# A change to a kernel

A Trainium2 kernel in raw Bass. Each change is traced through the code before it is run; then its result is given, and at the end why.

## The inputs

From the reference program:

~~~python
kernel_name = 'mk_macaron_d2_jaxref_r8_be6ae6'
~~~

The reference program's inputs, by name, type and shape:

~~~text
L0_attn_x: float32 [16, 512, 128]
L0_attn_WQ: float32 [128, 128]
L0_attn_WK: float32 [128, 128]
L0_attn_WV: float32 [128, 128]
L0_ffn_Wg: float32 [128, 8]
L0_ffn_bg: float32 [8]
L0_ffn_W1: float32 [8, 128, 512]
L0_ffn_b1: float32 [8, 512]
L0_ffn_W2: float32 [8, 512, 128]
L0_ffn_b2: float32 [8, 128]
L1_attn_W_in: float32 [512, 128]
L1_attn_conv_w1: float32 [256, 4]
L1_attn_conv_b1: float32 [256]
L1_attn_conv_w2: float32 [256, 4]
L1_attn_conv_b2: float32 [256]
L1_attn_conv_gates: float32 [2]
L1_attn_W_x: float32 [96, 256]
L1_attn_W_dt: float32 [256, 64]
L1_attn_b_dt: float32 [256]
L1_attn_A_log: float32 [256, 16]
L1_attn_D_param: float32 [256]
L1_attn_W_out: float32 [128, 256]
L1_ffn_gate_w: float32 [128, 8]
L1_ffn_w1: float32 [8, 128, 512]
L1_ffn_b1: float32 [8, 512]
L1_ffn_w2: float32 [8, 512, 128]
L1_ffn_b2: float32 [8, 128]
L1_ffn_gamma: float32 [128]
L1_ffn_beta: float32 [128]
~~~

## The kernel

This version passes the check below. Parts that the changes do not touch are left out, as marked.

~~~python
import concourse.bass as bass
from concourse import mybir
from contextlib import ExitStack
F32 = mybir.dt.float32
BF16 = mybir.dt.bfloat16
I32 = mybir.dt.int32
U32 = mybir.dt.uint32
ALU = mybir.AluOpType
ACT = mybir.ActivationFunctionType
AX = mybir.AxisListType
P = 128
BATCH, SEQ, D = 16, 512, 128
TOKENS = BATCH * SEQ
TILES = TOKENS // P
SEQ_TILES = SEQ // P
EXPERTS, TOPK, HIDDEN = 8, 2, 512
FT = HIDDEN // P
BLOCK = 256
BANK = 512
RING = 4
# ... lines 21 to 24 left out
ROW = D + 1 + TOPK
# ... lines 26 to 33 left out
PACK = HIDDEN + FT * D + FT
EPS = 1e-5
NEG = -1e30
SCALE = D ** -0.5
INNER, STATES, RANK, TAPS = 256, 16, 64, 4
DT = INNER // P
PAD = 2 * (TAPS - 1)
class Chain:
    def __init__(self, eng, sem):
        self.eng, self.sem, self.n, self.base = eng, sem, 0, None
    def turn(self, i, per, turns):
        self.base, self.start, self.per, self.turns = i * per, self.n, per, turns
# ... lines 46 to 49 left out
    def link(self, ins):
        ins.then_inc(self.sem, 1)
        self.n += 1
        at = self.n
        yield
        self.eng.wait_ge(self.sem, at if self.base is None else self.base + at)
    def __call__(self, ins):
        straight(self.link(ins))
def straight(*parts):
    for part in parts:
        for _ in part:
            pass
def then(*parts):
    for part in parts:
        yield from part
def weave(*parts):
    parts = list(parts)
    while parts:
        for part in list(parts):
            if next(part, parts) is parts:
                parts.remove(part)
class Between:
    def __init__(self):
        self.parts = []
# ... lines 74 to 79 stand in the diff
                self.parts.remove(part)
    def finish(self):
        while self.parts:
            self.step()
class Core:
    pass
class Stage:
    def __init__(self, nc, name):
        self.nc, self.name, self.ctx, self.sems = nc, name, ExitStack(), []
    def sem(self, n):
        self.sems.append(self.nc.alloc_semaphore(f"{self.name}_{n}"))
# ... lines 91 to 104 left out
def rows_of(x, t, n=1):
    v = x[:, bass.ds(t, n), :]
    return v.rearrange("p a d -> p (a d)") if n == 1 else v
def sequences(eng, body, chain=None, links=0, steps=BATCH, tail=1):
    turns = (steps - 3 - tail) // 2
# ... lines 110 to 120 left out
class Norm:
    def __init__(self, st, k, name, double=False, tiles=SEQ_TILES, cut=None):
        self.k, self.w, self.cut = k, 2 if double else 1, cut or (lambda s: (s * tiles, tiles))
        self.asked, self.logged, self.rooted, self.begun = (st.sem(f"{name}_{n}") for n in ("asked", "logged", "rooted", "begun"))
        self.stats = st.sb(f"{name}_stats", [P, tiles, 6])
        self.scaled = st.sem(f"{name}_scaled")
        self.mean, self.odd, self.var, self.shift, self.back = (st.sb(f"{name}_{n}", [P, tiles]) for n in ("mean", "odd", "var", "shift", "back"))
        self.shifted, self.root, self.newton, self.rstd = (st.sb(f"{name}_{n}", [P, self.w, tiles]) for n in ("shifted", "root", "newton", "rstd"))
    def dve_stats(self, nc, chain, s):
        chain.eng.sem_inc(self.begun, 1)
        t0, T = self.cut(s)
        st, m, o, v, w = self.stats[:, 0:T, :], self.mean[:, 0:T], self.odd[:, 0:T], self.var[:, 0:T], self.shifted[:, :, 0:T]
# ... lines 133 to 139 left out
        yield from chain.link(nc.vector.scalar_tensor_tensor(out=o, in0=o, scalar=0.25, in1=o, op0=ALU.mult, op1=ALU.mult))
        yield from chain.link(nc.vector.scalar_tensor_tensor(out=v, in0=v, scalar=1.0 / D, in1=o, op0=ALU.mult, op1=ALU.add))
        last = nc.vector.tensor_scalar(w[:, 0, :], v, EPS, None, ALU.add)
# ... lines 143 to 145 left out
    def act_root(self, nc, act, s):
        T = self.cut(s)[1]
        act.wait_ge(self.asked, s + 1)
        nc.scalar.activation(self.root[:, :, 0:T], self.shifted[:, :, 0:T], ACT.Ln).then_inc(self.logged, 1)
        act.wait_ge(self.logged, s + 1)
        nc.scalar.activation(self.root[:, :, 0:T], self.root[:, :, 0:T], ACT.Exp, scale=-0.5).then_inc(self.rooted, 1)
    def dve_finish(self, nc, dve, chain, s):
        T = self.cut(s)[1]
        root, newton, shifted, rstd = (v[:, :, 0:T] for v in (self.root, self.newton, self.shifted, self.rstd))
        dve.wait_ge(self.rooted, s + 1)
        yield from chain.link(nc.vector.scalar_tensor_tensor(out=newton, in0=root, scalar=-0.5, in1=root, op0=ALU.mult, op1=ALU.mult))
        yield from chain.link(nc.vector.tensor_tensor(newton, newton, shifted, ALU.mult))
        yield from chain.link(nc.vector.scalar_tensor_tensor(out=rstd, in0=newton, scalar=1.5, in1=root, op0=ALU.add, op1=ALU.mult))
# ... lines 159 to 176 stand in the diff
        self.scattered = [st.sem(f"r_scattered{i}") for i in range(1 if self.whole else 2)]
        self.zeroed, self.tabled, self.counted = st.sem("r_zeroed"), st.sem("r_tabled"), st.sem("r_counted")
        self.xn = st.sb("r_xn", places + [ROW])
        self.xnT = st.sb("r_xnT", [P, T * P])
        self.L, self.prob, self.work = (st.sb(f"r_{n}", [P, T, EXPERTS]) for n in ("L", "prob", "work"))
        self.top, self.inv = st.sb("r_top", [P, T]), st.sb("r_inv", [P, T])
        self.pv = st.sb("r_pv", [P, 2, T])
        self.hot = st.sb("r_hot", [P, T, TOPK * EXPERTS])
        self.hot_bf = st.sb("r_hot_bf", [P, T, TOPK * EXPERTS], BF16)
        self.pos = st.sb("r_pos", [P, T, TOPK * EXPERTS])
        self.run = st.sb("r_run", [P, TOPK * EXPERTS])
# ... lines 188 to 205 stand in the diff
        yield from n.dve_finish(nc, dve, chain, s)
        last = n.dve_scales(nc, s)
        if not self.first:
            yield from chain.link(nc.vector.scalar_tensor_tensor(out=n.back[:, 0:T], in0=n.mean[:, 0:T], scalar=-0.5, in1=n.rstd[:, 0, 0:T], op0=ALU.mult, op1=ALU.mult))
            last = nc.vector.tensor_scalar(n.rstd[:, 0, 0:T], n.rstd[:, 0, 0:T], 0.5, 1.0, ALU.mult, ALU.add)
        last.then_inc(n.scaled, 1)
        self.free(dve, b, turn)
        nc.vector.tensor_scalar(self.rows(s, b)[:, :, D], k.token[:, bass.ds(t0, T)], 1.0, None, ALU.mult)
    def act_0(self, nc, act, s, b, turn):
        self.act_rows(nc, act, s, b, turn)
        if not self.first:
            self.act_back(nc, act, s)
    def act_rows(self, nc, act, s, b, turn):
        self.free(act, b, turn)
        self.norm.act_apply(nc, act, self.rows(s, b), s).then_inc(self.normed, 1)
    def act_back(self, nc, act, s):
        n = self.norm
        t0, T = self.cut(s)
# ... lines 224 to 226 left out
    def pe_1a(self, nc, pe, s, b):
        psT, xn = self.psT(b), self.rows(s, b)
        pe.wait_ge(self.normed, s + 1)
        for j in range(self.cut(s)[1]):
            last = nc.tensor.transpose(psT[:, j * P:(j + 1) * P], xn[:, j, 0:D], self.k.ident[:, :])
        last.then_inc(self.flipped, 1)
    def pe_1b(self, nc, pe, s, b):
        psL = self.psL(b)
        pe.wait_ge(self.turned, s + 1)
        for j in range(self.cut(s)[1]):
            last = nc.tensor.matmul(psL[:, j * EXPERTS:(j + 1) * EXPERTS], self.xnT[:, j * P:(j + 1) * P], self.k.gate_w[:, 0 if self.first else 1, :], start=True, stop=True)
        last.then_inc(self.scored, 1)
    def act_1(self, nc, act, s, b):
        n = self.cut(s)[1] * P
        act.wait_ge(self.flipped, s + 1)
        if self.first:
            nc.scalar.activation(self.xnT[:, 0:n], self.psT(b)[:, 0:n], ACT.Copy).then_inc(self.turned, 1)
        else:
            nc.scalar.activation(self.xnT[:, 0:n], self.psT(b)[:, 0:n], ACT.Identity, scale=self.k.gamma[:, :], bias=self.k.beta[:, :]).then_inc(self.turned, 1)
# ... lines 246 to 249 left out
    def dve_2a(self, nc, dve, chain, s, b):
        T = self.cut(s)[1]
        L, top, src = self.L[:, 0:T, :], self.top[:, 0:T], self.psL(b)[:, 0:T * EXPERTS].rearrange("p (t e) -> p t e", t=T)
        dve.wait_ge(self.scored, s + 1)
        if self.first:
            yield from chain.link(nc.vector.tensor_tensor(L, src, self.k.bg[:, :].rearrange("p (a e) -> p a e", a=1).to_broadcast([P, T, EXPERTS]), ALU.add))
            src = L
        yield from chain.link(nc.vector.tensor_reduce(top, src, AX.X, ALU.max))
        nc.vector.tensor_tensor(L, src, self.wide(top, T), ALU.subtract).then_inc(self.centred, 1)
    def act_2(self, nc, act, s):
        T = self.cut(s)[1]
        act.wait_ge(self.centred, s + 1)
        nc.scalar.activation(self.prob[:, 0:T, :], self.L[:, 0:T, :], ACT.Exp).then_inc(self.exped, 1)
    def dve_2b(self, nc, dve, chain, s, b):
        T = self.cut(s)[1]
        k, prob, work, hot, top, inv = self.k, self.prob[:, 0:T, :], self.work[:, 0:T, :], self.hot[:, 0:T, :], self.top[:, 0:T], self.inv[:, 0:T]
# ... lines 266 to 281 left out
    def pe_2(self, nc, pe, s, b):
        psP, W, T = self.psP(b), TOPK * EXPERTS, self.cut(s)[1]
        pe.wait_ge(self.chosen, s + 1)
        for j in range(T + 1):
            for i in range(j):
                last = nc.tensor.matmul(psP[:, j * W:(j + 1) * W], self.k.ones[:, :], self.hot_bf[:, i, :], start=(i == 0), stop=(j == T and i == T - 1))
            if j < T:
                last = nc.tensor.matmul(psP[:, j * W:(j + 1) * W], self.k.before[:, :], self.hot_bf[:, j, :], start=(j == 0), stop=True)
        last.then_inc(self.placed, 1)
    def dve_2c(self, nc, dve, chain, s, b):
        k, W, T = self.k, TOPK * EXPERTS, self.cut(s)[1]
        psP, pos, row = self.psP(b), self.pos[:, 0:T, :], self.row[:, 0:T, :]
        dve.wait_ge(self.placed, s + 1)
        yield from chain.link(nc.vector.tensor_tensor(pos, psP[:, 0:T * W].rearrange("p (t c) -> p t c", t=T), self.all4(self.run[:, :], T), ALU.add))
        nc.vector.tensor_tensor(self.run[:, :], psP[:, T * W:(T + 1) * W], self.run[:, :], ALU.add).then_inc(self.counted, 1)
        yield from chain.link(nc.vector.tensor_tensor(pos, pos, self.hot[:, 0:T, :], ALU.mult))
        yield from chain.link(nc.vector.tensor_reduce(row, pos.rearrange("p t (c e) -> p t c e", c=TOPK), AX.X, ALU.add))
        nc.vector.tensor_copy(self.ids(s, b), row.rearrange("p t c -> p (t c)")).then_inc(self.rowed, 1)
    def dve_start(self, nc):
        return nc.vector.tensor_copy(self.run[:, :], self.k.small[:, BASE:BASE + TOPK * EXPERTS])
    def links(self):
        return (3, 2, 11 + 2, 3) if self.first else (3 + 1, 1, 11 + 2, 3)
    def pool_start(self, pool):
        self.last_row = pool.to_reg(DUMP - 1)
    def pool(self, pool, s, b):
        for i in range(self.copies(s)):
            self.pool_one(pool, s, b, i)
    def pool_one(self, pool, s, b, i):
        if i == 0:
            pool.wait_ge(self.rowed, s + 1)
            pool.sem_inc(self.taken, 1)
        pool.indirect_dma_start(out=self.k.xslots[:, :], out_offset=bass.IndirectOffsetOnAxis(ap=self.ids(s, b)[:, i:i + 1].bitcast(U32), axis=0),
                                in_=self.rows(s, b)[:, i // 2, :], in_offset=None, bounds_check=self.last_row, oob_is_err=False).then_inc(self.scattered[0 if self.whole else b], 16)
    def dve_tables(self, nc, dve, chain, st):
        k, E = self.k, EXPERTS
        names = "n1 start length nblk end before ones".split()
        n1, start, length, nblk, end, before, ones = (st.sb(f"r_{n}", [P, E]) for n in names)
# ... lines 319 to 356 left out
        chain(nc.vector.tensor_copy(k.block_row[:, :], row_f[:, :]))
        chain(nc.vector.tensor_tensor(late[:, :, :], owner[:, :, :], per_block(middle), ALU.mult))
        chain(nc.vector.tensor_reduce(of_block[:, :], late[:, :, :], AX.X, ALU.add))
        chain(nc.vector.tensor_tensor(k.middle[:, :], of_block[:, :], row_f[:, :], ALU.subtract))
        chain(nc.vector.tensor_tensor(late[:, :, :], owner[:, :, :], per_block(k.small[:, EIGHT:EIGHT + E]), ALU.mult))
        chain(nc.vector.tensor_reduce(of_block[:, :], late[:, :, :], AX.X, ALU.add))
        nc.vector.tensor_copy(k.owner[:, :], of_block[:, :])
    def sp_landed(self, sp):
        if self.whole:
# ... lines 366 to 372 stand in the diff
        at = [sp.value_load(self.k.pad_row[0:1, e:e + 1], min_val=0, max_val=DUMP - BLOCK) for e in range(EXPERTS)]
        if self.first:
            self.sp_landed(sp)
        for r in at:
            sp.dma_start(self.k.xslots[bass.ds(r, BLOCK), :].rearrange("(p r) d -> p (r d)", p=P), empty).then_inc(self.zeroed, 16)
        if not self.first:
            self.sp_landed(sp)
        sp.wait_ge(self.zeroed, EXPERTS * 16)
def clear_rows(nc, rows):
    rows = rows.rearrange("p (r d) -> p r d", d=ROW)
# ... lines 383 to 385 left out
class Take:
    def __init__(self, st, k, source, tiles=SEQ_TILES, cut=None):
        self.k, self.source, self.cut = k, source, cut or (lambda s: (s * tiles, tiles))
        self.arrived = [st.sem(f"t_arrived{i}") for i in range(2)]
        self.taken, self.summed = st.sem("t_taken"), st.sem("t_summed")
        self.store = st.sb("t_rows", [P, 2, tiles, TOPK * D])
    def load(self, eng, s):
        t0, T = self.cut(s)
        if s >= 2:
            eng.wait_ge(self.taken, s - 1)
        rows = self.source[t0 * TOPK * P:(t0 + T) * TOPK * P, :].rearrange("(t p c) d -> p t (c d)", p=P, c=TOPK)
        eng.dma_start(self.store[:, s % 2, 0:T, :], rows).then_inc(self.arrived[s % 2], 16)
    def pe(self, nc, pe, s, b, turn, out):
        T = self.cut(s)[1]
        pe.wait_ge(self.arrived[b], turn * 16 + 16)
# ... lines 401 to 406 left out
    def dve_sum(self, nc, dve, s, total):
        t0, T = self.cut(s)
# ... lines 409 to 412 left out
    def dve(self, nc, dve, chain, s, b, turn):
        t0, T = self.cut(s)
        x = self.k.X[:, bass.ds(t0, T), :]
        dve.wait_ge(self.arrived[b], turn * 16 + 16)
        for c in range(TOPK):
            yield from chain.link(nc.vector.tensor_tensor(x, x, self.store[:, b, 0:T, c * D:(c + 1) * D], ALU.add))
        dve.sem_inc(self.taken, 1)
STEPS = [SEQ_TILES, SEQ_TILES] + [2 * SEQ_TILES] * (TILES // SEQ_TILES // 2 - 1)
def route_stage(nc, k, name, source, first, x=None, here=(), blank=(), w=None):
    with Stage(nc, name) as st:
        st.sems.extend(here)
        psT, psL, psP = st.pb("psT", [P, 2 * SEQ_TILES * P]), st.pb("psL", [P, 2, BANK]), st.pb("psP", [P, BANK])
        R = Router(st, k, first, lambda b: psT[:, :], lambda b: psL[:, b % 2, :], lambda b: psP[:, :], STEPS)
        G = Take(st, k, source, max(STEPS), R.cut) if source is not None else None
# ... lines 427 to 430 left out
            nothing = st.sb("nothing", [P, BLOCK])
        if w:
            tap, gmax = st.sb("tap", [P, 2, TAPS, INNER]), st.sb("gmax", [P, 1])
        last = len(STEPS) - 1
        block = st.block()
        @block.vector
        def _(dve):
# ... lines 438 to 442 left out
            def stats(s):
                if G:
                    G.dve_sum(nc, dve, s, psG)
                else:
                    dve.wait_ge(here[s], 16)
                straight(R.norm.dve_stats(nc, chain, s))
# ... lines 449 to 476 left out
        def _(act):
# ... lines 478 to 493 left out
        def _(pe):
# ... lines 495 to 534 left out
        G = Take(st, k, source)
        linked, added, saved = st.sem("linked"), st.sem("added"), st.sem("saved")
# ... lines 537 to 555 left out
    t0, T = sum(STEPS[:s]), STEPS[s]
# ... lines 557 to 595 left out
def blocks_stage(nc, k, name, pack, down_bias, gelu, target, affine=False):
    with Stage(nc, name) as st:
# ... lines 598 to 601 left out
        x_flipped, xT_ready, h_summed, h_ready, y_summed, y_biased, y_ready, weighed, g_ready, sent = map(
            sem, ("x_flipped", "xT_ready", "h_summed", "h_ready", "y_summed", "y_biased", "y_ready", "weighed", "g_ready", "sent"))
        W = sb("W", [P, RING, PACK])
# ... lines 605 to 616 left out
        def turns(eng, one):
# ... lines 618 to 626 left out
        def _(sp):
# ... lines 628 to 644 left out
        def _(pool):
            last_row = pool.to_reg(NOWHERE - 1)
            def one(j, q, t):
# ... lines 648 to 656 left out
        def _(pe):
# ... lines 658 to 662 left out
            def one(j, q, t):
# ... lines 664 to 681 left out
        def _(act):
            with act.Fori(0, TURNS) as t:
                for q in range(RING):
                    b = q % 2
                    for f in range(FT):
                        act.wait_ge(h_summed, (t * RING + q) * FT + f + 1)
                        nc.scalar.activation(H[:, b, f, :], psH[:, f, 0:BLOCK], gelu, bias=W[:, q, HIDDEN + FT * D + f:HIDDEN + FT * D + f + 1]).then_inc(h_ready, 1)
        @block.vector
        def _(dve):
            def turn_in(j, q):
                dve.wait_ge(x_flipped, j + 1)
                b, rows = q % 2, psX[:, 0:BLOCK]
                if affine:
                    nc.vector.tensor_scalar(xT[:, b, :], rows, k.gamma[:, :], k.beta[:, :], ALU.mult, ALU.add).then_inc(xT_ready, 1)
                else:
                    nc.vector.tensor_copy(xT[:, b, :], rows).then_inc(xT_ready, 1)
# ... lines 698 to 706 left out
            def one(j, q, t):
# ... lines 708 to 720 left out
def attention_stage(nc, k, wqkv, source):
    with Stage(nc, "att") as st:
        sem, sb, pb = st.sem, st.sb, st.pb
        w_ready, linked, normed, flipped, turned, q_summed, k_summed, v_summed, qk_ready, v_ready = map(
            sem, ("w_ready", "linked", "normed", "flipped", "turned", "q_summed", "k_summed", "v_summed", "qk_ready", "v_ready"))
        scored, topped, exped, p_flipped, p_turned, summed, added, holed, cleared = map(
            sem, ("scored", "topped", "exped", "p_flipped", "p_turned", "summed", "added", "holed", "cleared"))
        W = sb("W", [P, 3, P])
        xn = sb("xn", [P, 4, D])
        xnT = sb("xnT", [P, SEQ])
        QT, KT = sb("QT", [P, 2, SEQ]), sb("KT", [P, 2, SEQ])
        V = sb("V", [P, 2, 4, D])
        hole, S, E, PT = (sb(n, [P, 2, SEQ]) for n in ("hole", "S", "E", "PT"))
        top, ntop, total, inv = (sb(n, [P, SEQ_TILES]) for n in ("top", "ntop", "total", "inv"))
        empty = sb("empty", [P, SPREAD * ROW])
        psT = pb("psT", [P, SEQ])
        psQ, psO = pb("psQ", [P, SEQ]), pb("psO", [P, D])
# ... lines 738 to 745 stand in the diff
        def _(sp):
            sp.dma_start(W[:, :, :], wqkv).then_inc(w_ready, 16)
# ... lines 748 to 782 stand in the diff
            def scores(s, b, i):
# ... lines 784 to 790 stand in the diff
                nc.tensor.matmul(psS[:, h, i * P:n], QT[:, b, i * P:n], KT[:, b, i * P:n], start=True, stop=False)
                nc.tensor.matmul(psS[:, h, i * P:n], k.ident_bf[:, :], k.causal[:, :], start=False, stop=True).then_inc(scored, 1)
            def flip_p(s, i):
                pe.wait_ge(exped, s * ST + i + 1)
                for j in range(i + 1):
                    ins = nc.tensor.transpose(psE[:, i % 2, j * P:(j + 1) * P], E[:, i % 2, j * P:(j + 1) * P], k.ident[:, :])
                ins.then_inc(p_flipped, 1)
            def weigh(s, b, i):
                t = s * ST + i
# ... lines 800 to 916 stand in the diff
            project_qk(0, 0)
            project_v(0, 0)
# ... lines 919 to 953 stand in the diff
                dve.wait_ge(exped, t + 1)
                yield from chain.link(nc.vector.reciprocal(inv[:, i:i + 1], total[:, i:i + 1]))
# ... lines 956 to 982 stand in the diff
        sem, sb, pb = st.sem, st.sb, st.pb
        Win, Wtap, Wx, Wdt, Wout, col, A, diag, mixer = k.Win, k.Wtap, k.Wx, k.Wdt, k.Wout, k.col, k.A, k.diag, k.mixer
        xn = sb("xn", [P, 4, D])
        hT = sb("hT", [P, PAD + SEQ])
        pre = sb("pre", [P, 2 * DT, SEQ])
        absv, soft = pre[:, 0:DT, :], pre[:, DT:, :]
        zs, xc, delta = (sb(n, [P, 2, DT, SEQ]) for n in ("zs", "xc", "delta"))
        low = sb("low", [RANK + 2 * STATES, SEQ])
# ... lines 991 to 993 left out
        ST, NB = SEQ_TILES, STATES
# ... lines 995 to 1000 left out
        psR, psY = pb("psR", [P, SEQ]), pb("psY", [P, DT, SEQ])
        bc_ready, rows_out = [sem(f"bc_ready{i}") for i in range(SLOTS)], sem("rows_out")
        G, N = Take(st, k, source), Norm(st, k, "n")
        R = Router(st, k, False, lambda b: psR[:, :], lambda b: psR[:, 0:4 * EXPERTS], lambda b: psR[:, 256:])
        linked, setup, normed, flipped, turned, fronted, emptied, z_fronted, z_done, silu_done, mixes, mixed = map(
            sem, "linked setup normed flipped turned fronted emptied z_fronted z_done silu_done mixes mixed".split())
        projected, low_ready, one_ready, dt_summed, v_half, v_ready, abs_ready, u_ready, l_ready, rest_ready, sized, delta_ready, ux_ready = map(
            sem, "projected low_ready one_ready dt_summed v_half v_ready abs_ready u_ready l_ready rest_ready sized delta_ready ux_ready".split())
        dA_ready, dBx_half, dBx_done, h_half, h_ready, hc_ready, y_summed, y_ready, out_summed, added, cleared = map(
            sem, "dA_ready dBx_half dBx_done h_half h_ready hc_ready y_summed y_ready out_summed added cleared".split())
        block = st.block()
        LAST = BATCH - 1
        there = lambda s: 0 <= s < BATCH
        fronts = [psX[:, 0, :], psX[:, 1, :], ux[:, 0, :], ux[:, 1, :]], [psY[:, 0, :], psY[:, 1, :]]
        def at_least(eng, signal, count):
            if count > 0:
                eng.wait_ge(signal, count)
        @block.sync
        def _(sp):
            def spread(s, b):
# ... lines 1021 to 1024 left out
                for c in range(CHUNKS):
                    if s > 0 or c >= SLOTS:
                        sp.wait_ge(hc_ready, s * NB + (c - SLOTS + 1) * CHUNK)
                    sp.dma_start(BC[:, c % SLOTS, :, :, :], both[:, :, c * CHUNK:(c + 1) * CHUNK, :].to_broadcast([P, 2, CHUNK, SEQ])).then_inc(bc_ready[c % SLOTS], 16)
# ... lines 1029 to 1036 left out
        def _(pe):
            def gather(s):
                if s == 1:
                    pe.wait_ge(G.taken, 1)
# ... lines 1041 to 1043 left out
            def flip(s):
                pe.wait_ge(normed, s + 1)
# ... lines 1046 to 1048 left out
                last.then_inc(flipped, 1)
# ... lines 1050 to 1110 left out
            def places(s):
                pe.wait_ge(added, min(s + 2, LAST))
                R.pe_2(nc, pe, s, s % 2)
# ... lines 1114 to 1309 left out
            def take(s):
                G.dve_sum(nc, dve, s, psR)
            def normalize(s):
                yield from N.dve_finish(nc, dve, chain, s)
                N.dve_scales(nc, s).then_inc(N.scaled, 1)
# ... lines 1315 to 1412 left out
        k.X = sb("X", [P, TILES, D])
        k.ident = sb("ident", [P, P])
        k.ident_bf = sb("ident_bf", [P, P], BF16)
        k.before = sb("before", [P, P], BF16)
        k.causal = sb("causal", [P, P], BF16)
        k.ones = sb("ones", [P, P], BF16)
        k.small = sb("small", [P, SMALL])
        k.bg = sb("bg", [P, EXPERTS])
        k.gate_w = sb("gate_w", [P, 2, EXPERTS])
# ... lines 1422 to 1466 left out
    rows = lambda n: a[f"L1_attn_{n}"].reshape(INNER, -1)
# ... lines 1468 to 1491 left out
~~~

## The check

Each version is built for the chip and then run in the instruction-level simulator with its race detector on. The run must end, and the outputs must be finite and agree with the reference within bounds. A version can fail by a data race, a semaphore race, a deadlock, NaN or inf, wrong values, a read of memory that it has not written, or a refusal by the build. The simulator fills memory that was never written with NaN and refuses most reads of bytes that still belong to an earlier tile.

## Change 1, to the kernel above

~~~diff
--- before.py
+++ after.py
@@ -74,6 +74,14 @@
     def begin(self, part):
         if next(part, self) is not self:
             self.parts.append(part)
+        return part
+    def end(self, part):
+        if part in self.parts:
+            self.parts.remove(part)
+            straight(part)
+    def under(self, part):
+        for _ in part:
+            self.step()
     def step(self):
         for part in list(self.parts):
             if next(part, self) is self:
@@ -159,18 +167,18 @@
     def dve_scales(self, nc, s):
         T = self.cut(s)[1]
         return nc.vector.scalar_tensor_tensor(out=self.shift[:, 0:T], in0=self.mean[:, 0:T], scalar=-1.0, in1=self.rstd[:, self.w - 1, 0:T], op0=ALU.mult, op1=ALU.mult)
-    def act_apply(self, nc, act, out, s):
+    def act_apply(self, nc, act, out, s, tiles=None):
         t0, T = self.cut(s)
         act.wait_ge(self.scaled, s + 1)
-        for j in range(T):
+        for j in tiles or range(T):
             last = nc.scalar.activation(out[:, j, 0:D], rows_of(self.k.X, t0 + j), ACT.Identity, bias=self.shift[:, j:j + 1], scale=self.rstd[:, self.w - 1, j:j + 1])
         return last
 class Router:
-    def __init__(self, st, k, first, psT, psL, psP, sizes=None):
+    def __init__(self, st, k, first, psT, psL, psP, sizes=None, ring=False):
         self.k, self.first, self.psT, self.psL, self.psP = k, first, psT, psL, psP
-        self.sizes, self.whole = sizes, sizes is not None
+        self.sizes, self.whole = sizes, sizes is not None and not ring
         T = self.tiles = max(sizes) if sizes else SEQ_TILES
-        places = [P, 1, TILES] if sizes else [P, 2, T]
+        places = [P, 1, TILES] if self.whole else [P, 2, T]
         self.norm = Norm(st, k, "r", double=not first, tiles=T, cut=self.cut)
         self.normed, self.flipped, self.turned, self.scored, self.centred = map(st.sem, ("r_normed", "r_flipped", "r_turned", "r_scored", "r_centred"))
         self.exped, self.chosen, self.placed, self.rowed, self.taken = map(st.sem, ("r_exped", "r_chosen", "r_placed", "r_rowed", "r_taken"))
@@ -188,18 +196,46 @@
         self.row = st.sb("r_row", [P, T, TOPK])
         self.idx = st.sb("r_idx", places + [TOPK], I32)
     def cut(self, s):
-        return (sum(self.sizes[:s]), self.sizes[s]) if self.whole else (s * self.tiles, self.tiles)
+        return (sum(self.sizes[:s]), self.sizes[s]) if self.sizes else (s * self.tiles, self.tiles)
     def rows(self, s, b):
         t0, T = self.cut(s)
-        return self.xn[:, 0, t0:t0 + T, :] if self.whole else self.xn[:, b, :, :]
+        return self.xn[:, 0, t0:t0 + T, :] if self.whole else self.xn[:, b, 0:T, :]
     def ids(self, s, b):
         t0, T = self.cut(s)
-        return (self.idx[:, 0, t0:t0 + T, :] if self.whole else self.idx[:, b, :, :]).rearrange("p t c -> p (t c)")
+        return (self.idx[:, 0, t0:t0 + T, :] if self.whole else self.idx[:, b, 0:T, :]).rearrange("p t c -> p (t c)")
     def copies(self, s):
         return TOPK * self.cut(s)[1]
     def free(self, eng, b, turn):
-        if not self.whole and not (isinstance(turn, int) and turn == 0):
+        if self.sizes and not self.whole:
+            if turn > 0:
+                eng.wait_ge(self.scattered[b], self.sent(b, turn))
+        elif not self.whole and not (isinstance(turn, int) and turn == 0):
             eng.wait_ge(self.scattered[b], turn * (TOPK * self.tiles * 16))
+    def sent(self, b, turns):
+        return TOPK * 16 * sum(self.sizes[b::2][:turns])
+    def halves(self, s):
+        return [range(j, j + SEQ_TILES) for j in range(0, self.cut(s)[1], SEQ_TILES)]
+    def half(self, s, h):
+        return sum(self.sizes[:s]) // SEQ_TILES + h + 1
+    def act_rows_half(self, nc, act, s, b, h):
+        if h == 0:
+            self.free(act, b, s // 2)
+        self.norm.act_apply(nc, act, self.rows(s, b), s, self.halves(s)[h]).then_inc(self.normed, 1)
+    def pe_flip_half(self, nc, pe, s, b, h, psT):
+        pe.wait_ge(self.normed, self.half(s, h))
+        for i, j in enumerate(self.halves(s)[h]):
+            last = nc.tensor.transpose(psT[:, i * P:(i + 1) * P], self.rows(s, b)[:, j, 0:D], self.k.ident[:, :])
+        last.then_inc(self.flipped, 1)
+    def act_turn_half(self, nc, act, s, h, psT):
+        act.wait_ge(self.flipped, self.half(s, h))
+        nc.scalar.activation(self.xnT[:, h * SEQ:(h + 1) * SEQ], psT[:, 0:SEQ], ACT.Copy).then_inc(self.turned, 1)
+    def pe_logits_half(self, nc, pe, s, b, h):
+        psL = self.psL(b)
+        pe.wait_ge(self.turned, self.half(s, h))
+        for j in self.halves(s)[h]:
+            last = nc.tensor.matmul(psL[:, j * EXPERTS:(j + 1) * EXPERTS], self.xnT[:, j * P:(j + 1) * P], self.k.gate_w[:, 0 if self.first else 1, :], start=True, stop=True)
+        if h == len(self.halves(s)) - 1:
+            last.then_inc(self.scored, 1)
     def dve_0(self, nc, dve, chain, s, b, turn):
         k, n = self.k, self.norm
         t0, T = self.cut(s)
@@ -366,7 +402,7 @@
             sp.wait_ge(self.scattered[0], TILES * TOPK * 16)
         else:
             for b in range(2):
-                sp.wait_ge(self.scattered[b], TILES // 2 * TOPK * 16)
+                sp.wait_ge(self.scattered[b], self.sent(b, len(self.sizes)) if self.sizes else TILES // 2 * TOPK * 16)
     def sp_pads(self, nc, sp, empty, cleared):
         sp.wait_ge(self.tabled, 1)
         sp.wait_ge(cleared, 1)
@@ -738,8 +774,15 @@
         psS, psE = pb("psS", [P, 2, SEQ]), pb("psE", [P, 2, SEQ])
         psR = pb("psR", [P, SEQ])
         G = Take(st, k, source)
-        N = Norm(st, k, "n")
-        R = Router(st, k, True, lambda b: psT[:, :], lambda b: psR[:, 0:4 * EXPERTS], lambda b: psR[:, 256:])
+        groups = [[s] for s in range(2)] + [[s, s + 1] for s in range(2, BATCH, 2)]
+        pairs = [[s, s + 1] for s in range(0, BATCH - 4, 2)] + [[s] for s in range(BATCH - 4, BATCH)]
+        tiles_of = lambda lists: [len(one) * SEQ_TILES for one in lists]
+        N = Norm(st, k, "n", tiles=2 * SEQ_TILES, cut=lambda g: (groups[g][0] * SEQ_TILES, len(groups[g]) * SEQ_TILES))
+        R = Router(st, k, True, None, lambda b: psR[:, 0:8 * EXPERTS], lambda b: psR[:, 256:], tiles_of(pairs), ring=True)
+        group_of = {s: g for g, one in enumerate(groups) for s in one}
+        ends = {one[-1]: g for g, one in enumerate(pairs)}
+        single = lambda g: len(pairs[g]) == 1
+        there = lambda s: 0 <= s < BATCH
         block = st.block()
         ST = SEQ_TILES
         @block.sync
@@ -748,35 +791,30 @@
             for s in range(BATCH):
                 G.load(sp, s)
             R.sp_pads(nc, sp, empty[:, :], cleared)
-        there = lambda s, d: not isinstance(s, int) or 0 <= s + d < BATCH
-        positive = lambda count: not isinstance(count, int) or count > 0
         @block.gpsimd
         def _(pool):
             R.pool_start(pool)
-            def body(s, b, turn, first, last):
-                if there(s, -2):
-                    R.pool(pool, s - 2, b)
-            sequences(pool, body, tail=3)
-            R.pool(pool, BATCH - 2, 0)
-            R.pool(pool, BATCH - 1, 1)
+            for g in range(len(pairs)):
+                R.pool(pool, g, g % 2)
         @block.tensor
         def _(pe):
             pe.wait_ge(w_ready, 16)
             def project_a(s):
                 pe.wait_ge(normed, s + 1)
-                if positive(s):
+                if s > 0:
                     pe.wait_ge(qk_ready, s * 2)
                 for j in range(ST):
                     ins = nc.tensor.transpose(psT[:, j * P:(j + 1) * P], xn[:, j, :], k.ident[:, :])
                 ins.then_inc(flipped, 1)
-            def project_qk(s):
+            def project_k(s):
                 pe.wait_ge(turned, s + 1)
-                if positive(s):
+                nc.tensor.matmul(psT[:, :], W[:, 1, :], xnT[:, :], start=True, stop=True).then_inc(k_summed, 1)
+            def project_q(s):
+                if s > 0:
                     pe.wait_ge(v_ready, s)
                 nc.tensor.matmul(psQ[:, :], W[:, 0, :], xnT[:, :], start=True, stop=True).then_inc(q_summed, 1)
-                nc.tensor.matmul(psT[:, :], W[:, 1, :], xnT[:, :], start=True, stop=True).then_inc(k_summed, 1)
             def project_v(s):
-                pe.wait_ge(qk_ready, s * 2 + 1)
+                pe.wait_ge(qk_ready, s * 2 + 2)
                 for j in range(ST):
                     ins = nc.tensor.matmul(psQ[:, j * P:(j + 1) * P], xnT[:, j * P:(j + 1) * P], W[:, 2, :], start=True, stop=True)
                 ins.then_inc(v_summed, 1)
@@ -784,7 +822,7 @@
                 t, h, n = s * ST + i, i % 2, (i + 1) * P
                 if i == 0:
                     pe.wait_ge(qk_ready, s * 2 + 2)
-                if positive(t - 1):
+                if t > 1:
                     pe.wait_ge(topped, t - 1)
                 if i > 0:
                     nc.tensor.matmul(psS[:, h, 0:i * P], QT[:, b, i * P:n], KT[:, b, 0:i * P], start=True, stop=True)
@@ -800,117 +838,145 @@
                 pe.wait_ge(p_turned, t + 1)
                 if i == 0:
                     pe.wait_ge(v_ready, s + 1)
-                if positive(t):
+                if t > 0:
                     pe.wait_ge(added, t)
                 for j in range(i + 1):
                     ins = nc.tensor.matmul(psO[:, :], PT[:, i % 2, j * P:(j + 1) * P], V[:, b, j, :], start=(j == 0), stop=(j == i))
                 ins.then_inc(summed, 1)
-            def body(s, b, turn, first, last):
+            def body(s, b):
+                due, placing = ends.get(s - 2), ends.get(s - 3)
                 for i in range(ST):
                     if i + 1 < ST:
                         scores(s, b, i + 1)
-                    elif there(s, 1):
+                    elif there(s + 1):
                         scores(s + 1, 1 - b, 0)
                     if i > 0:
                         flip_p(s, i - 1)
-                    elif there(s, -1):
+                    elif there(s - 1):
                         flip_p(s - 1, ST - 1)
                     if i >= 2:
                         weigh(s, b, i - 2)
-                    elif there(s, -1):
+                    elif there(s - 1):
                         weigh(s - 1, 1 - b, i + 2)
-                    if i == 0 and there(s, -2):
-                        if there(s, 1):
+                    if i == 0 and due is not None:
+                        if there(s + 1):
                             pe.wait_ge(turned, s + 2)
-                        R.pe_1a(nc, pe, s - 2, b)
+                        R.pe_flip_half(nc, pe, due, due % 2, 0, psT)
                     if i == 1:
-                        if there(s, -2):
-                            if positive(s - 2):
-                                pe.wait_ge(R.rowed, s - 2)
-                            R.pe_1b(nc, pe, s - 2, b)
-                        if there(s, 1):
-                            project_qk(s + 1)
-                    if i == 2 and there(s, 1):
-                        project_v(s + 1)
+                        if due is not None:
+                            if not single(due):
+                                pe.wait_ge(v_ready, s + 1)
+                                R.pe_flip_half(nc, pe, due, due % 2, 1, psQ)
+                            if due > 0:
+                                pe.wait_ge(R.centred, due)
+                            R.pe_logits_half(nc, pe, due, due % 2, 0)
+                        if there(s + 1):
+                            project_k(s + 1)
+                        if due is not None and not single(due):
+                            R.pe_logits_half(nc, pe, due, due % 2, 1)
+                        if there(s + 1):
+                            project_q(s + 1)
+                    if i == 2:
+                        if there(s + 1):
+                            project_v(s + 1)
+                        if placing is not None and not single(placing):
+                            places(placing)
                     if i == 3:
-                        if there(s, -2):
-                            R.pe_2(nc, pe, s - 2, b)
-                        if there(s, 2):
+                        if due is not None and single(due):
+                            places(due)
+                        if there(s + 2):
                             project_a(s + 2)
+            def places(g):
+                if g > 0:
+                    pe.wait_ge(R.rowed, g)
+                R.pe_2(nc, pe, g, g % 2)
+            def route(g):
+                R.pe_flip_half(nc, pe, g, g % 2, 0, psT)
+                pe.wait_ge(R.centred, g)
+                R.pe_logits_half(nc, pe, g, g % 2, 0)
             project_a(0)
-            project_qk(0)
+            project_k(0)
+            project_q(0)
             project_v(0)
             scores(0, 0, 0)
             project_a(1)
-            sequences(pe, body, tail=3)
-            s, b = BATCH - 1, 1
+            for s in range(BATCH):
+                body(s, s % 2)
+            s, b, g = BATCH - 1, 1, len(pairs) - 1
             flip_p(s, 3)
-            R.pe_1a(nc, pe, s - 1, 0)
-            pe.wait_ge(R.rowed, s - 1)
-            R.pe_1b(nc, pe, s - 1, 0)
+            route(g - 1)
             weigh(s, b, 2)
             weigh(s, b, 3)
-            R.pe_2(nc, pe, s - 1, 0)
-            R.pe_1a(nc, pe, s, b)
-            pe.wait_ge(R.rowed, s)
-            R.pe_1b(nc, pe, s, b)
-            R.pe_2(nc, pe, s, b)
+            places(g - 1)
+            route(g)
+            places(g)
         @block.scalar
         def _(act):
             act.preload_act_table_set("natural_log_exp_and_others")
             def normal(s):
-                N.act_apply(nc, act, xn, s).then_inc(normed, 1)
+                g = group_of[s]
+                t0, four = N.cut(g)[0], xn[:, :, :]
+                act.wait_ge(N.scaled, g + 1)
+                for j in range(ST):
+                    n = s * ST + j - t0
+                    last = nc.scalar.activation(four[:, j, :], rows_of(k.X, s * ST + j), ACT.Identity, bias=N.shift[:, n:n + 1], scale=N.rstd[:, 0, n:n + 1])
+                last.then_inc(normed, 1)
             def turn_rows(s):
                 act.wait_ge(flipped, s + 1)
                 nc.scalar.activation(xnT[:, :], psT[:, :], ACT.Copy).then_inc(turned, 1)
             def project_qk(s, b):
+                act.wait_ge(k_summed, s + 1)
+                nc.scalar.activation(KT[:, b, :], psT[:, :], ACT.Copy).then_inc(qk_ready, 1)
                 act.wait_ge(q_summed, s + 1)
                 nc.scalar.activation(QT[:, b, :], psQ[:, :], ACT.Copy).then_inc(qk_ready, 1)
-                act.wait_ge(k_summed, s + 1)
-                nc.scalar.activation(KT[:, b, :], psT[:, :], ACT.Copy).then_inc(qk_ready, 1)
             def project_v(s, b):
                 act.wait_ge(v_summed, s + 1)
                 nc.scalar.activation(V[:, b, :, :], psQ[:, :].rearrange("p (a d) -> p a d", a=4), ACT.Copy).then_inc(v_ready, 1)
             def turn_p(s, i):
                 t, n = s * ST + i, (i + 1) * P
                 act.wait_ge(p_flipped, t + 1)
-                if positive(t - 1):
+                if t > 1:
                     act.wait_ge(summed, t - 1)
                 nc.scalar.activation(PT[:, i % 2, 0:n], psE[:, i % 2, 0:n], ACT.Copy).then_inc(p_turned, 1)
-            def body(s, b, turn, first, last):
+            def body(s, b):
+                due, fresh = ends.get(s - 2), ends.get(s - 1)
                 for i in range(ST):
                     t, n = s * ST + i, (i + 1) * P
-                    if i == 2 and there(s, -2):
-                        R.act_2(nc, act, s - 2)
                     act.wait_ge(topped, t + 1)
-                    if positive(t - 1):
+                    if t > 1:
                         act.wait_ge(p_flipped, t - 1)
                     nc.scalar.activation(E[:, i % 2, 0:n], S[:, i % 2, 0:n], ACT.Exp, bias=ntop[:, i:i + 1], scale=SCALE,
                                          accum_out=total[:, i:i + 1]).then_inc(exped, 1)
                     if i > 0:
                         turn_p(s, i - 1)
-                    elif there(s, -1):
+                    elif there(s - 1):
                         turn_p(s - 1, ST - 1)
                     if i == 0:
-                        if there(s, -2):
-                            R.act_1(nc, act, s - 2, b)
-                        if there(s, 2):
-                            N.act_root(nc, act, s + 2)
+                        if due is not None:
+                            R.act_turn_half(nc, act, due, 0, psT)
+                            if not single(due):
+                                R.act_rows_half(nc, act, due, due % 2, 1)
+                        if s % 2 == 0 and there(s + 2):
+                            N.act_root(nc, act, group_of[s + 2])
                     if i == 1:
-                        if there(s, 1):
+                        if due is not None and not single(due):
+                            R.act_turn_half(nc, act, due, 1, psQ)
+                        if there(s + 1):
                             project_qk(s + 1, 1 - b)
-                        if there(s, -1):
-                            R.norm.act_root(nc, act, s - 1)
                     if i == 2:
-                        if there(s, 1):
+                        if there(s + 1):
                             project_v(s + 1, 1 - b)
-                        if there(s, 2):
+                        if due is not None:
+                            R.act_2(nc, act, due)
+                        if there(s + 2):
                             normal(s + 2)
+                        if fresh is not None:
+                            R.norm.act_root(nc, act, fresh)
                     if i == 3:
-                        if there(s, 2):
+                        if there(s + 2):
                             turn_rows(s + 2)
-                        if there(s, -1):
-                            R.act_0(nc, act, s - 1, 1 - b, turn - 1 + b)
+                        if fresh is not None:
+                            R.act_rows_half(nc, act, fresh, fresh % 2, 0)
             N.act_root(nc, act, 0)
             normal(0)
             turn_rows(0)
@@ -919,35 +985,36 @@
             N.act_root(nc, act, 1)
             normal(1)
             turn_rows(1)
-            sequences(act, body, tail=3)
-            s, b = BATCH - 1, 1
+            for s in range(BATCH):
+                body(s, s % 2)
+            s, b, g = BATCH - 1, 1, len(pairs) - 1
             turn_p(s, 3)
-            R.act_1(nc, act, s - 1, 0)
-            R.act_2(nc, act, s - 1)
-            R.norm.act_root(nc, act, s)
-            R.act_0(nc, act, s, b, s // 2)
-            R.act_1(nc, act, s, b)
-            R.act_2(nc, act, s)
+            R.act_turn_half(nc, act, g - 1, 0, psT)
+            R.act_2(nc, act, g - 1)
+            R.norm.act_root(nc, act, g)
+            R.act_rows_half(nc, act, g, g % 2, 0)
+            R.act_turn_half(nc, act, g, 0, psT)
+            R.act_2(nc, act, g)
         @block.vector
         def _(dve):
             chain = Chain(dve, linked)
             clear_rows(nc, empty[:, :]).then_inc(cleared, 1)
             chain(R.dve_start(nc))
-            def stats(s, b, turn):
-                yield from G.dve(nc, dve, chain, s, b, turn)
-                yield from N.dve_stats(nc, chain, s)
-            def normalize(s):
-                yield from N.dve_finish(nc, dve, chain, s)
-                N.dve_scales(nc, s).then_inc(N.scaled, 1)
+            small = Between()
+            def take(s):
+                return G.dve(nc, dve, chain, s, s % 2, s // 2)
+            def normalize(g):
+                yield from N.dve_finish(nc, dve, chain, g)
+                N.dve_scales(nc, g).then_inc(N.scaled, 1)
             def mask(s, i):
                 t, n, h = s * ST + i, (i + 1) * P, i % 2
                 dve.wait_ge(scored, t + 1)
                 yield from chain.link(nc.vector.tensor_scalar(hole[:, h, 0:n], psS[:, h, 0:n], 0.0, NEG, ALU.is_equal, ALU.mult))
-                if positive(t - 1):
+                if t > 1:
                     dve.wait_ge(exped, t - 1)
                 dve.sem_inc(holed, 1)
-                chain(nc.vector.tensor_tensor_reduce(out=S[:, h, 0:n], in0=psS[:, h, 0:n], in1=hole[:, h, 0:n], scale=1.0, scalar=3.0 * NEG,
-                                                     op0=ALU.add, op1=ALU.max, accum_out=top[:, i:i + 1]))
+                yield from chain.link(nc.vector.tensor_tensor_reduce(out=S[:, h, 0:n], in0=psS[:, h, 0:n], in1=hole[:, h, 0:n], scale=1.0, scalar=3.0 * NEG,
+                                                                     op0=ALU.add, op1=ALU.max, accum_out=top[:, i:i + 1]))
                 nc.vector.tensor_scalar(ntop[:, i:i + 1], top[:, i:i + 1], -SCALE, None, ALU.mult).then_inc(topped, 1)
             def finish(s, i):
                 t = s * ST + i
@@ -956,27 +1023,65 @@
                 dve.wait_ge(summed, t + 1)
                 nc.vector.scalar_tensor_tensor(out=rows_of(k.X, t), in0=psO[:, :], scalar=inv[:, i:i + 1], in1=rows_of(k.X, t),
                                                op0=ALU.mult, op1=ALU.add).then_inc(added, 1)
-            def renormalize(s):
-                dve.wait_ge(added, (s + 1) * ST)
-                yield from R.norm.dve_stats(nc, chain, s)
-            straight(stats(0, 0, 0), normalize(0), stats(1, 1, 0), normalize(1))
-            def body(s, b, turn, first, last):
-                before, ahead, older = there(s, -1), there(s, 2), there(s, -2)
-                weave(then(mask(s, 0), finish(s - 1, 2) if before else ()), stats(s + 2, b, turn + 1) if ahead else iter(()))
-                straight(mask(s, 1))
-                if before:
-                    straight(finish(s - 1, 3), renormalize(s - 1))
-                if older:
-                    straight(R.dve_2a(nc, dve, chain, s - 2, b))
-                weave(then(mask(s, 2), finish(s, 0)), normalize(s + 2) if ahead else iter(()), R.dve_2b(nc, dve, chain, s - 2, b) if older else iter(()))
-                weave(then(mask(s, 3), finish(s, 1), R.dve_2c(nc, dve, chain, s - 2, b) if older else ()),
-                      R.dve_0(nc, dve, chain, s - 1, 1 - b, turn - 1 + b) if before else iter(()))
-            sequences(dve, body, chain, 2 * (3 * ST + 2 + 4 + 3 + 4 + sum(R.links())), tail=3)
-            s, b = BATCH - 1, 1
-            straight(finish(s, 2), R.dve_2a(nc, dve, chain, s - 1, 0), finish(s, 3))
-            weave(R.dve_2b(nc, dve, chain, s - 1, 0), renormalize(s))
-            weave(R.dve_2c(nc, dve, chain, s - 1, 0), R.dve_0(nc, dve, chain, s, b, s // 2))
-            straight(R.dve_2a(nc, dve, chain, s, b), R.dve_2b(nc, dve, chain, s, b), R.dve_2c(nc, dve, chain, s, b))
+            def renormalize(g):
+                dve.wait_ge(added, (pairs[g][-1] + 1) * ST)
+                yield from R.norm.dve_stats(nc, chain, g)
+            def measure(*of):
+                for s in of:
+                    yield from take(s)
+                yield from N.dve_stats(nc, chain, group_of[of[0]])
+            straight(measure(0), normalize(0), measure(1), normalize(1))
+            for s in range(BATCH):
+                due, fresh, placing, ahead = ends.get(s - 2), ends.get(s - 1), ends.get(s - 3), group_of.get(s + 2)
+                stats = None
+                small.under(mask(s, 0))
+                small.step()
+                if s == 0:
+                    stats = small.begin(measure(2, 3))
+                elif s % 2 and there(s + 3):
+                    small.begin(measure(s + 3, s + 4))
+                if there(s - 1):
+                    small.under(finish(s - 1, 2))
+                    small.step()
+                small.under(mask(s, 1))
+                small.step()
+                if there(s - 1):
+                    small.under(finish(s - 1, 3))
+                    small.step()
+                if s % 2 == 0 and ahead is not None:
+                    if stats is not None:
+                        small.end(stats)
+                    small.begin(normalize(ahead))
+                if fresh is not None:
+                    stats = small.begin(renormalize(fresh))
+                if due is not None:
+                    scoring = small.begin(R.dve_2a(nc, dve, chain, due, due % 2))
+                small.under(mask(s, 2))
+                small.step()
+                if placing is not None and not single(placing):
+                    small.begin(R.dve_2c(nc, dve, chain, placing, placing % 2))
+                if due is not None:
+                    small.end(scoring)
+                    choosing = small.begin(R.dve_2b(nc, dve, chain, due, due % 2))
+                small.under(finish(s, 0))
+                small.step()
+                if due is not None and single(due):
+                    small.end(choosing)
+                small.under(mask(s, 3))
+                small.step()
+                if fresh is not None:
+                    small.end(stats)
+                    small.begin(R.dve_0(nc, dve, chain, fresh, fresh % 2, fresh // 2))
+                if due is not None and single(due):
+                    small.begin(R.dve_2c(nc, dve, chain, due, due % 2))
+                small.under(finish(s, 1))
+                small.step()
+            small.finish()
+            s, g = BATCH - 1, len(pairs) - 1
+            straight(finish(s, 2), R.dve_2a(nc, dve, chain, g - 1, (g - 1) % 2), finish(s, 3))
+            weave(R.dve_2b(nc, dve, chain, g - 1, (g - 1) % 2), renormalize(g))
+            weave(R.dve_2c(nc, dve, chain, g - 1, (g - 1) % 2), R.dve_0(nc, dve, chain, g, g % 2, g // 2))
+            straight(R.dve_2a(nc, dve, chain, g, g % 2), R.dve_2b(nc, dve, chain, g, g % 2), R.dve_2c(nc, dve, chain, g, g % 2))
             R.dve_tables(nc, dve, chain, st)
 def scan_stage(nc, k, source):
     with Stage(nc, "ssm") as st:
~~~

### Trace

1. The diff, in order.
- `Between`: `begin` returns its part; `end` and `under` are new.
- `act_apply` takes a tile range.
- `Router` gains `ring`: rings of two with `sizes`, new `free`, `sent` and half-group methods; touches `r_xn`, `r_xnT`, `r_idx`, `scattered`.
- `sp_landed` uses `sent`.
- Attention: `groups`, `pairs`; `N` and `R` sized for 8 tiles; `psL` is `psR[:, 0:64]`, `psP` is `psR[:, 256:]`.
- Pool: one loop over pairs.
- PE: K before Q, half flips in `psT` and `psQ`, `places` at i==2 or 3, and the `rowed` wait before logits becomes `centred`.
- ACT: half turns, half rows, moved roots.
- DVE: everything small runs through `small`.

2. Group arithmetic. `pairs` has six pairs and four singles, so the sizes are [8]*6+[4]*4, or 64 tiles. `scattered[0]` ends at 32·(8+8+8+4+4)=1024, equal to the old total; `scattered[1]` likewise. `half(5,1)` is 40//4+2=12 and `half(6,0)` is 48//4+1=13, with no gap. `pe_2` writes (8+1)·16=144 columns of the 256 in `psP`. PSUM remains at psT 1, psQ 1, psO 1, psS 2, psE 2, psR 1, which is eight banks. The `None` passed for `psT` is never called in this stage.

3. Is `psT` overwritten before ACT reads it? The half 0 flip waits `turned` s+2. `project_k(s+1)` follows `R.pe_logits_half(...,0)`, which waits for `R.turned`. `project_a(s+2)` waits `qk_ready` 2(s+2). All three uses are fenced.

4. `psQ`: the half 1 flip waits `v_ready` s+1; `project_q` comes after the half 1 logits, which wait `R.turned`; `project_v` now waits `qk_ready` 2s+2, both copies. ACT issues KT then QT, matching PE's K then Q. Closed by those waits.

5. The `N` buffers. `normalize(ahead)` in body 2 overwrites `rstd`, last read by `normal(3)` in ACT body 1. `dve_finish` waits `rooted`, and `act_root` for that group is issued by ACT after `normal(3)`. `measure(4, 5)` gets about 18 advances in body 1 before it must have asked for the root, enough for four adds and the statistics. In body 0 `small.end(stats)` finishes it explicitly.

6. Can DVE wait on `placed` before issuing `chosen`? For group 0, `dve_2b` begins in body 3 after `mask(3,2)`: 1 advance, then 2, 3, 2 in body 3, then 3, 2, 3, 2, 3 in body 4, total 21 before `dve_2c(0)` begins. The 13 links need 14. For singles, `small.end(choosing)` finishes it before `mask(s,3)`. PE needs only `mask(s,2)` and `finish(s,0)` to reach `places`. No cycle.

7. The `R.norm` handshake: `renormalize` is ended after `mask(s,3)`, the root is at ACT i==2, and `dve_0` waits for it afterwards. `scaled` comes at the fourth advance, in `mask(s+1,0)`, whose `scored` does not need the rows ACT is waiting to write. The ring waits are met: `dve_0(7)` needs group 5 scattered, and `dve_2c(5)` has its four advances by `mask(14,3)`.

8. `psR` is one bank holding both `psL` and `psP`. The old code waited `R.rowed` before the logits, keeping them off the bank while DVE read `psP`. Is that still ordered with `centred`? Body 5: both reads of `dve_2c(0)` are issued under `finish(4,0)`; PE's `scores(5,2)` before the logits waits `topped` 21, incremented later by DVE. In the tail, `scaled` 9 and 10 come after both `psP` reads in the interleaving, and the flips wait on rows made from them. Ordered, though only indirectly.

9. The same bank the other way: `dve_2a` reads `psL` while PE runs `places`. For pairs, due falls on odd s and placing on even s. At s=14, `ends.get(12)`=6 is due and single, while `ends.get(11)`=5 is placing. PE body 14: `R.pe_logits_half(6, 0)` at i==1 increments `scored` to 7; at i==2 come `scores(14,3)`, `flip_p(14,1)`, `weigh(14,0)`, `project_v(15)`, then `places(5)` writing `psR[:, 256:]`. DVE body 14, after `mask(14,1)` and `finish(13,3)`, begins `dve_2a(6)`, whose first op reads `psR[:, 0:32]`.

10. What would put that read before the write? `scores(14,3)` waits `topped` 58, from `mask(14,1)`. `weigh` waits `added` 56, from `finish(13,3)`. `places(5)` waits `rowed` 5 and `chosen` 6, the twelfth advance of `dve_2b(5)`, reached in `finish(13,2)`. `exped` and `p_turned` come from ACT i<=1, `qk_ready` 32 also. `centred` 7 is waited on only at group 7. Every increment precedes the read in DVE's order. In the opposite direction, `scored` 7 fires before `places`. The two accesses are unordered. The PSUM page of the Trainium skill says that TensorE writes and VectorE reads in the same bank and quadrant collide even on disjoint columns, and must be guarded by bank.

11. Also in body 14: `dve_2c(5)` has issued only its first link when `dve_2b(6)` begins; its multiply still has to read `hot`. Whether the first op of `dve_2b` writes `hot` is in left-out lines, so this stays undecided.

12. Forecast: counts, rings and waits otherwise hold. The one printed-line fault is in `psR` at s=14, where `places(5)` writes and `dve_2a(6)` reads with nothing between them. It is expected to be reported as a bank conflict, though columns are disjoint and a detector comparing only bytes could let it through.

Verdict before the run: it fails with a data race (chance of passing: 42 in 100).

### Result

The version failed with a data race.

~~~text
PsumBankConflict: PSUM bank conflict (core 0): PE WRITE(att_psR) and the earlier DVE READ(att_psR) both use PSUM bank 7, partitions 0-31, and nothing orders them: the earlier instruction is DVE instruction #1780 and engine PE is only synchronized with DVE instructions through #1775.
Prior Instruction I-7109 : DVE TensorTensor wait:S[att_r_scored]>=7 out=[dt.float32@att_r_L_set:[[64, 128], [1, 32]]] in=[dt.float32@att_psR_set:[[512, 128], [1, 32]], dt.float32@bg_set:[[8, 128], [0, 4], [1, 8]]] op=AluOpType.add  update:S[att_linked]++1
Current Instruction I-4520 :  PE Matmult wait:S[att_r_chosen]>=6 out=[dt.float32@att_psR_set+256:[[512, 128], [1, 16]]] in=[dt.bfloat16@att_r_hot_bf_set:[[128, 128], [1, 16]], dt.bfloat16@before_set:[[128, 128], [1, 128]]] start_tensor_calc=True stop_tensor_calc=True tile_size=(128, 128) tile_position=(0, 0) 
~~~

## Trying a fix

Steps 9 and 10 found it: I-7109, DVE #1780, is `dve_2a(6)` reading `psL`; I-4520 is `places(5)`, synchronized only through #1775. `places` must wait for `centred` 7. Step 11's undecided `hot` overlap is likely the next fault, so `dve_2c(5)` also finishes before `dve_2b(6)`.

~~~diff
--- before.py
+++ after.py
@@ -881,4 +881,6 @@
                             project_v(s + 1)
                         if placing is not None and not single(placing):
+                            if due is not None:
+                                pe.wait_ge(R.centred, due + 1)
                             places(placing)
                     if i == 3:
@@ -1060,5 +1062,7 @@
                 small.step()
                 if placing is not None and not single(placing):
-                    small.begin(R.dve_2c(nc, dve, chain, placing, placing % 2))
+                    sending = small.begin(R.dve_2c(nc, dve, chain, placing, placing % 2))
+                    if due is not None:
+                        small.end(sending)
                 if due is not None:
                     small.end(scoring)
~~~

`centred` 7 follows the `psL` read, so the write comes after it. No cycle: `dve_2a(6)` needs three advances, one at `begin` and two in `mask(14, 2)`, so it increments `centred` before `dve_2c(5)` waits for `placed` 6. Ending `dve_2c(5)` adds only waits on its own links. Both edits act at s=14 alone. Wrong values or a tail fault, hidden by the early stop, remain possible. Chance of passing: 76 in 100.

The patched version passed the check.

The run confirms that the bank conflict no longer stops the check; the patched version was not run on a chip. The `centred` wait cures the fault. It gives up the overlap of `places(5)` with `dve_2a(6)`, in body 14 alone. The second hunk guards an overlap on `hot` guessed from left-out lines. No run tested it alone, so its need is unproven; it gives up interleaving `dve_2c(5)` with `finish(14, 0)` and `mask(14, 3)`.

## Why change 1 failed

The PSUM page of the Trainium skill and the message give the deciding rule: a TensorE write and a VectorE access in one bank and quadrant need ordering, disjoint columns included.

Before the change, logits and `pe_2` in one body served the same group. `pe_2` waited for `chosen`, raised after that group's `dve_2a`, and the next logits waited for `rowed`. Now body 14 mixes two groups.

On a chip an overlap would raise `PSUM_COLLISION` and can corrupt the read, by that page; no chip run shows it.

The trace in hindsight. The forecast of failure was right, by the true cause. Steps 9 and 10 decided it.

Step 8 is false in "both reads of `dve_2c(0)` are issued under `finish(4,0)`". `small.begin` issues the first, before `finish(4,0)`; only the second is issued under it. The ordering it concludes still holds.

Step 10's "`centred` 7 is waited on only at group 7" holds for PE alone: on ACT, `act_2(6)` also waits for it. The conclusion stands, because nothing that PE waits for before `places(5)` comes after that wait on ACT.

Step 5's count for the statistics, and the place of the `chosen` increment in steps 6 and 10 and in the account above, rest on left-out lines.

Step 11's doubt about `hot` is not settled by the result. The patched version does not have that overlap, because `small.end(sending)` finishes `dve_2c(5)` before `dve_2b(6)` begins. Step 12's doubt is settled: the check compares banks, not only bytes.

To carry over. When pipelined groups change size mid-stream and two uses share a PSUM bank, trace the body where the first group of the new size meets the last of the old, and look for a wait in each direction between the matmul writes and the VectorE reads.
